# Reordered the units at the start of each stage and re-timed the row result chain on the scalar and vector engines

A Trainium2 kernel in raw Bass, reviewed for correctness before it was run.

## The reference

~~~python
import numpy as np
import jax
import jax.numpy as jnp
def _softmax(x, axis=-1):
    return jax.nn.softmax(x, axis=axis)
def _gelu(x):
    return jax.nn.gelu(x, approximate=True)
def _silu(x):
    return jax.nn.silu(x)
def _sigmoid(x):
    return jax.nn.sigmoid(x)
def _layernorm(x, axis=-1, eps=1e-05):
    m = jnp.mean(x, axis=axis, keepdims=True)
    v = jnp.var(x, axis=axis, keepdims=True)
    return (x - m) / jnp.sqrt(v + eps)
def _scatter_add(tgt, idx, src, axis=0):
    return tgt.at[idx].add(src)
def _segment_sum(src, seg, n):
    return jax.ops.segment_sum(src, seg, n)
kernel_name = 'mk_adj_preln_d2_adj_r2_2010b6'
def setup_inputs(seed: int=0):
    np.random.seed(seed)
    _w = jnp.asarray
    def _rec_inputs():
        import jax
        import jax.numpy as jnp
        _gk = jax.random.key(seed)
        x = -0.000929 + 1 * jax.random.normal(jax.random.fold_in(_gk, 1), (8192, 64), jnp.float32)
        _a = jax.random.bernoulli(jax.random.fold_in(_gk, 2), 0.000244141, (8192, 8192))
        _a = jnp.logical_or(_a, jnp.swapaxes(_a, -1, -2))
        _a = jnp.logical_or(_a, jnp.eye(8192, dtype=bool))
        _af = _a.astype(jnp.float32)
        _af = _af * jax.random.uniform(jax.random.fold_in(_gk, 3), (8192, 8192), jnp.float32, 0.05, 1)
        adj = _af
        return (x, adj)
    x, adj = _rec_inputs()
    def _L0_gnn_setup():
        import jax, jax.numpy as jnp
        import numpy as np
        P_DROP = 0.1
        key = jax.random.key(seed)
        k1, k2, k3 = jax.random.split(key, 3)
        N, D = (8192, 64)
        x = jax.random.normal(k1, (N, D), dtype=jnp.float32)
        adj = jax.random.uniform(k2, (N, N), dtype=jnp.float32)
        u = jax.random.uniform(k3, (N, D), dtype=jnp.float32)
        return {'x': x, 'adj': adj, 'u': u}
    _L0_gnn_all = _L0_gnn_setup()
    _L0_gnn_in = {k: v for k, v in _L0_gnn_all.items() if k in ('u',)}
    del _L0_gnn_all
    def _L1_gnn_setup():
        import jax, jax.numpy as jnp
        import numpy as np
        N = 8192
        F_IN = 64
        F_OUT = 64
        key = jax.random.key(seed)
        k1, k2, k3 = jax.random.split(key, 3)
        inp = jax.random.normal(k1, (N, F_IN), dtype=jnp.float32)
        adj = jax.random.uniform(k2, (N, N), dtype=jnp.float32)
        limit = np.sqrt(6.0 / (F_IN + F_OUT)).astype(np.float32)
        W = jax.random.uniform(k3, (F_IN, F_OUT), dtype=jnp.float32, minval=-limit, maxval=limit)
        b = jnp.zeros((F_OUT,), dtype=jnp.float32)
        return {'input': inp, 'adj': adj, 'W': W, 'b': b}
    _L1_gnn_all = _L1_gnn_setup()
    _L1_gnn_in = {k: v for k, v in _L1_gnn_all.items() if k in ('W', 'b')}
    del _L1_gnn_all
    return {'x': x, 'adj': adj, 'L0_gnn_u': _L0_gnn_in['u'], 'L1_gnn_W': _L1_gnn_in['W'], 'L1_gnn_b': _L1_gnn_in['b']}
def reference(x, adj, L0_gnn_u, L1_gnn_W, L1_gnn_b):
    import jax
    import jax.numpy as jnp
    def _L0_gnn_ref(x, adj, u):
        import jax, jax.numpy as jnp
        import numpy as np
        P_DROP = 0.1
        keep = (u >= P_DROP).astype(x.dtype)
        x_drop = x * keep / (1.0 - P_DROP)
        return jnp.matmul(adj, x_drop)
    def _L1_gnn_ref(input, adj, W, b):
        import jax, jax.numpy as jnp
        import numpy as np
        N = 8192
        F_IN = 64
        F_OUT = 64
        h = input @ W
        out = adj @ h + b
        return out
    h = jnp.maximum(_layernorm(x, axis=-1), 0.0)
    x = x + _L0_gnn_ref(h, adj, L0_gnn_u)
    h = jnp.maximum(_layernorm(x, axis=-1), 0.0)
    x = x + _L1_gnn_ref(h, adj, L1_gnn_W, L1_gnn_b)
    return x
_drawn_inputs = setup_inputs
def setup_inputs(seed=0):
    import zlib
    import numpy as np
    out = dict(_drawn_inputs(seed))
    spreads = {'L1_gnn_b': (0.0, 0.1)}
    factors = {}
    for name, (base, spread) in spreads.items():
        noise = np.random.default_rng([zlib.crc32(name.encode()), seed]).standard_normal(out[name].shape)
        drawn = base * np.exp(spread * noise) if base else spread * noise
        out[name] = jnp.asarray(drawn.astype(out[name].dtype))
    for name, factor in factors.items():
        out[name] = (out[name] * factor).astype(out[name].dtype)
    return out
~~~

## The kernel before

This version passed the check below.

~~~python
import concourse.bass as bass
from concourse import mybir
from contextlib import ExitStack
P = 128
N = 8192
D = 64
BLK = 512
BLOCKS = N // BLK
TILES = BLK // P
BAND = 2
SLOTS = 10
CHUNK_TILES = 2
CHUNKS = TILES // CHUNK_TILES
SPLIT_BUFS = 3
COPY_BUFS = 3
H2_BUFS = 3
SUM_BANKS = 6
ROW_BANKS = 2
LEAD = 5
LAST_STAGES = 2
GROUPS = [(0, 1), (1, 2)] + [(k, k + 2) for k in range(2, BLOCKS, 2)]
SCRATCH_SLOTS = 4
DROP = 0.1
EPS = 1e-05
class Unit:
    def __init__(self, kind, i, k):
        self.kind = kind
        self.unsplit = kind in ("plain", "both")
        self.i, self.k = i, k
class Sum:
    def __init__(self, kind, i):
        self.kind, self.i = kind, i
def order_of_units():
    units, row_end = [], {}
    seen = set()
    behind = []
    for s in range(BLOCKS + 1):
        split, whole, last = [], [], []
        if s < BLOCKS:
            split = [Unit("one", s, k) for k in range(s + BAND + 1, BLOCKS)]
            split += [Unit("one", s, k) for k in range(s, min(s + BAND + 1, BLOCKS))]
            whole = [Unit("both", s, k) for k in range(s)]
            whole, last = whole[:-1], whole[-1:]
            if s == 0:
                split = [Unit("plain" if k % 2 else "one", 0, k) for k in range(BLOCKS)]
        again = []
        for i in range(s - BAND - 1):
            if s >= BLOCKS - LAST_STAGES or i % 2 == s % 2:
                ks = [k for k in range(i + BAND + 1, s) if (i, k) not in seen]
                seen.update((i, k) for k in ks)
                again.append([Unit("two", i, k) for k in ks])
        kept = [[Unit("two", i, s - 1)] for i in range(max(0, s - 1 - BAND), s)] if s else []
        half = len(again) // 2
        second = kept[:1] + again[:half] + kept[1:2] + again[half:] + kept[2:]
        second = [q for q in second if q]
        if s == BLOCKS:
            for batch in behind + second:
                units += batch
            break
        now = second[:-1] if len(second) > 3 else second
        start = LEAD / (len(split) + len(whole) + len(now))
        mixed = [((n + 0.5) / len(split), [t]) for n, t in enumerate(split)]
        mixed += [(n / len(whole), [t]) for n, t in enumerate(whole)]
        mixed += [(start + (1 - start) * (n + 0.5) / len(now), batch) for n, batch in enumerate(now)]
        for batch in behind:
            units += batch
        for _, batch in sorted(mixed, key=lambda m: m[0]):
            units += batch
        units += last
        behind = second[len(now):]
        row_end[s] = max(n for n, t in enumerate(units) if t.i == s and t.kind != "two")
    return units, row_end
def plan():
    units, row_end = order_of_units()
    where = {}
    loads, sums = [], []
    last_use = {}
    for n, u in enumerate(units):
        u.n = n
        last_use[(u.i, u.k), u.kind == "two" and u.k > u.i + BAND] = n
    for n, u in enumerate(units):
        again = u.kind == "two" and u.k > u.i + BAND
        kept = u.kind == "two" and not again
        if kept:
            u.load = where[u.i, u.k]
        else:
            keep = u.kind in ("one", "plain") and u.k <= u.i + BAND
            load = {"i": u.i, "k": u.k, "last": last_use[(u.i, u.k), False] if keep else n, "index": len(loads)}
            loads.append(load)
            where[u.i, u.k] = u.load = load
    free = [-1] * (SLOTS - SCRATCH_SLOTS) + [BLOCKS] * SCRATCH_SLOTS
    holder = [None] * SLOTS
    uses = [0] * SLOTS
    for load in loads:
        slot = min(range(SLOTS), key=lambda q: free[q])
        load["slot"], load["before"] = slot, holder[slot]
        uses[slot] += 1
        load["arrived"] = 16 * uses[slot]
        load["scratch"] = slot >= SLOTS - SCRATCH_SLOTS and holder[slot] is None
        holder[slot], free[slot] = load, load["last"]
    chunks = unsplits = 0
    for u in units:
        u.first_chunk = chunks
        if u.unsplit:
            unsplits += 1
        else:
            chunks += CHUNKS
        u.chunks, u.unsplits = chunks, unsplits
    open_sums = {}
    for u in units:
        if u.kind == "two":
            key = ("band", u.i) if u.k <= u.i + BAND else ("batch", u.i)
        else:
            key = (u.kind, u.i)
        if key[0] == "batch" and key in open_sums and units[open_sums[key].last + 1] is not u:
            del open_sums[key]
        if key not in open_sums:
            open_sums[key] = Sum(*key)
            open_sums[key].first = u.n
            sums.append(open_sums[key])
        u.sum = open_sums[key]
        u.sum.last = u.n
    results = []
    for s in sums:
        if s.kind in ("one", "plain", "both"):
            s.at = row_end[s.i]
        else:
            s.at = s.last
    for s, at in row_end.items():
        results.append({"at": at, "row": s, "sums": [q for q in sums if q.kind in ("one", "plain", "both") and q.i == s]})
    results += [{"at": q.at, "row": None, "i": q.i, "sums": [q]} for q in sums if q.kind not in ("one", "plain", "both")]
    results.sort(key=lambda r: r["at"])
    copies = 0
    for n, r in enumerate(results):
        r["index"] = n
        for q in sorted(r["sums"], key=lambda q: q.last):
            q.copy = copies
            q.result = n
            copies += 1
    bank_free = [(-1, None)] * SUM_BANKS
    for q in sorted(sums, key=lambda q: q.first):
        bank = min(range(SUM_BANKS), key=lambda b: bank_free[b][0])
        q.bank, q.before = bank, bank_free[bank][1]
        assert bank_free[bank][0] < q.first, "more open sums than banks"
        bank_free[bank] = (q.at, q)
    return units, loads, results
def bass_gnn(nc, x, adj, u, w, b, out):
    f32, f32r = mybir.dt.float32, mybir.dt.float32r
    ALU, ACT, AX = mybir.AluOpType, mybir.ActivationFunctionType, mybir.AxisListType
    units, loads, results = plan()
    last_result_of = {}
    for r in results:
        last_result_of[r["row"] if r["row"] is not None else r["i"]] = r["index"]
    copied = {q.copy: q for r in results for q in r["sums"]}
    last_h2_use = {t.k: t for t in units if t.kind == "two"}
    with ExitStack() as ctx:
        def sb(name, shape, dt=f32):
            return ctx.enter_context(nc.sbuf_tensor(name, shape, dt))
        def sem(name):
            return ctx.enter_context(nc.semaphore(name))
        blocks = sb("blocks", [P, SLOTS, TILES * BLK])
        adj_hi = sb("adj_hi", [P, SPLIT_BUFS, CHUNK_TILES * BLK], f32r)
        adj_lo = sb("adj_lo", [P, SPLIT_BUFS, CHUNK_TILES * BLK], f32r)
        xd_split = sb("xd_split", [P, N // P, 2 * D], f32r)
        pair = sb("pair", [P, N // P, 2 * D])
        h2_split = sb("h2_split", [P, H2_BUFS, TILES, 2 * D], f32r)
        rows = sb("rows", [P, N // P, D])
        sums_sb = sb("sums_sb", [P, COPY_BUFS, BLK])
        fold = sb("fold", [P, D])
        fold_w = sb("fold_w", [P, D])
        pair_w = sb("pair_w", [P, 2 * D])
        bias = sb("bias", [P, D])
        eps = sb("eps", [P, 1])
        total = sb("total", [P, N // P])
        square = sb("square", [P, N // P])
        dev = sb("dev", [P, N // P])
        total2 = sb("total2", [P, TILES])
        square2 = sb("square2", [P, TILES])
        dev2 = sb("dev2", [P, TILES])
        centred2 = sb("centred2", [P, TILES, D])
        squares2 = sb("squares2", [P, TILES, D])
        scratch = blocks[:, SLOTS - SCRATCH_SLOTS:SLOTS, :].rearrange("p s n -> p (s n)")
        u_sb = scratch[:, 0:N // P * D].rearrange("p (t d) -> p t d", d=D)
        centred = scratch[:, N // P * D:2 * N // P * D].rearrange("p (t d) -> p t d", d=D)
        banks = ctx.enter_context(nc.psum_tensor("banks", [P, SUM_BANKS, BLK], f32))
        row_banks = ctx.enter_context(nc.psum_tensor("row_banks", [P, ROW_BANKS, BLK], f32))
        block_arrived = [sem(f"block_arrived{n}") for n in range(SLOTS)]
        x_arrived = [sem(f"x_arrived{n}") for n in range(len(GROUPS))]
        u_arrived = [sem(f"u_arrived{n}") for n in range(len(GROUPS))]
        weights_arrived = sem("weights_arrived")
        cleared = sem("cleared")
        constants = sem("constants")
        x_step = sem("x_step")
        warm = sem("warm")
        x_centred = sem("x_centred")
        x_squared = sem("x_squared")
        x_summed = sem("x_summed")
        x_dev = sem("x_dev")
        x_scale = sem("x_scale")
        keep_ready = sem("keep_ready")
        keep_scaled = sem("keep_scaled")
        xd_ready = sem("xd_ready")
        xd_hi_ready = sem("xd_hi_ready")
        xd_split_ready = sem("xd_split_ready")
        adj_hi_ready = sem("adj_hi_ready")
        adj_lo_ready = sem("adj_lo_ready")
        chunk_used = sem("chunk_used")
        unsplit_used = sem("unsplit_used")
        sum_copied = sem("sum_copied")
        result_ready = sem("result_ready")
        result_used = sem("result_used")
        h2_step = sem("h2_step")
        h2_summed = sem("h2_summed")
        h2_dev = sem("h2_dev")
        h2_ready = sem("h2_ready")
        stored = sem("stored")
        block = ctx.enter_context(nc.Block())
        def wait_sum_complete(eng, q):
            t = units[q.last]
            if t.unsplit:
                eng.wait_ge(unsplit_used, t.unsplits)
            else:
                eng.wait_ge(chunk_used, t.chunks)
        def tiles_of(k):
            return slice(k * TILES, (k + 1) * TILES)
        @block.sync
        def _(sp):
            t = slice(0, GROUPS[0][1] * TILES)
            sp.dma_start(rows[:, t, :], x[:, t, :]).then_inc(x_arrived[0], 16)
            sp.dma_start(u_sb[:, t, :], u[:, t, :]).then_inc(u_arrived[0], 16)
            for load in loads:
                before = load["before"]
                if before is not None:
                    t = units[before["last"]]
                    if t.unsplit:
                        sp.wait_ge(unsplit_used, t.unsplits)
                    else:
                        sp.wait_ge(adj_lo_ready, t.chunks)
                elif load["scratch"]:
                    sp.wait_ge(xd_ready, len(GROUPS))
                sp.dma_start(blocks[:, load["slot"], :], adj[load["i"] * BLOCKS + load["k"], :, :])\
                    .then_inc(block_arrived[load["slot"]], 16)
            order = sorted(range(BLOCKS), key=lambda i: last_result_of[i])
            for i in order:
                sp.wait_ge(result_used, last_result_of[i] + 1)
                sp.dma_start(out[:, tiles_of(i), :], rows[:, tiles_of(i), :]).then_inc(stored, 16)
            sp.wait_ge(stored, 16 * BLOCKS)
        @block.gpsimd
        def _(pool):
            nc.gpsimd.memset(eps[:, :], EPS).then_inc(cleared, 1)
            nc.gpsimd.memset(fold[:, :], 0.0).then_inc(cleared, 1)
            nc.gpsimd.memset(pair_w[:, :], 0.0).then_inc(cleared, 1)
            pool.wait_ge(cleared, 3)
            nc.gpsimd.affine_select(out=fold[:, :], in_=fold[:, :], compare_op=ALU.not_equal, fill=1.0,
                                    base=0, pattern=[[-1, D]], channel_multiplier=1).then_inc(cleared, 1)
            nc.gpsimd.affine_select(out=pair_w[:, 0:D], in_=pair_w[:, 0:D], compare_op=ALU.not_equal, fill=1.0,
                                    base=0, pattern=[[-1, D]], channel_multiplier=1).then_inc(cleared, 1)
            pool.wait_ge(cleared, 5)
            nc.gpsimd.affine_select(out=fold[:, :], in_=fold[:, :], compare_op=ALU.not_equal, fill=1.0,
                                    base=-D, pattern=[[-1, D]], channel_multiplier=1).then_inc(constants, 1)
            pool.dma_start(pair_w[D:P, D:2 * D], w).then_inc(weights_arrived, 16)
            pool.dma_start(fold_w[0:D, :], w).then_inc(weights_arrived, 16)
            pool.dma_start(fold_w[D:P, :], w).then_inc(weights_arrived, 16)
            pool.dma_start(bias[:, :], b.rearrange("(a n) -> a n", a=1).to_broadcast([P, D]))\
                .then_inc(weights_arrived, 16)
            for g, (k0, k1) in enumerate(GROUPS):
                t = slice(k0 * TILES, k1 * TILES)
                pool.wait_ge(u_arrived[g], 16)
                nc.gpsimd.tensor_scalar(u_sb[:, t, :], u_sb[:, t, :], DROP, 1.0 / (1.0 - DROP),
                                        ALU.is_ge, ALU.mult).then_inc(keep_ready, 1)
                pool.wait_ge(keep_ready, g + 1)
                pool.wait_ge(x_scale, g + 1)
                shape = [P, (k1 - k0) * TILES, D]
                nc.gpsimd.tensor_tensor(u_sb[:, t, :], u_sb[:, t, :], square[:, t].unsqueeze(2).to_broadcast(shape),
                                        ALU.mult).then_inc(keep_scaled, 1)
        @block.scalar
        def _(act):
            for g, (k0, k1) in list(enumerate(GROUPS))[1:]:
                t = slice(k0 * TILES, k1 * TILES)
                act.dma_start(rows[:, t, :], x[:, t, :]).then_inc(x_arrived[g], 16)
                act.dma_start(u_sb[:, t, :], u[:, t, :]).then_inc(u_arrived[g], 16)
            act.wait_ge(cleared, 1)
            def square_x(g):
                t = slice(GROUPS[g][0] * TILES, GROUPS[g][1] * TILES)
                act.wait_ge(x_centred, g + 1)
                nc.scalar.activation(pair[:, t, D:2 * D], centred[:, t, :], ACT.Square).then_inc(x_squared, 1)
            def deviation_x(g):
                t = slice(GROUPS[g][0] * TILES, GROUPS[g][1] * TILES)
                act.wait_ge(x_summed, g + 1)
                nc.scalar.activation(dev[:, t], square[:, t], ACT.Sqrt, bias=eps[:, 0:1], scale=1.0 / D)\
                    .then_inc(x_dev, 1)
            def xd_hi(g):
                t = slice(GROUPS[g][0] * TILES, GROUPS[g][1] * TILES)
                act.wait_ge(xd_ready, g + 1)
                nc.scalar.activation(xd_split[:, t, 0:D], pair[:, t, 0:D], ACT.Copy).then_inc(xd_hi_ready, 1)
            def split(t, chunks=range(CHUNKS)):
                act.wait_ge(block_arrived[t.load["slot"]], t.load["arrived"])
                for c in chunks:
                    n = t.first_chunk + c
                    if n >= SPLIT_BUFS:
                        act.wait_ge(chunk_used, n - SPLIT_BUFS + 1)
                    nc.scalar.activation(adj_hi[:, n % SPLIT_BUFS, :],
                                         blocks[:, t.load["slot"], c * CHUNK_TILES * BLK:(c + 1) * CHUNK_TILES * BLK],
                                         ACT.Copy).then_inc(adj_hi_ready, 1)
            def copy_out(r):
                for q in sorted(r["sums"], key=lambda q: q.copy):
                    wait_sum_complete(act, q)
                    if q.copy >= COPY_BUFS:
                        act.wait_ge(result_ready, copied[q.copy - COPY_BUFS].result + 1)
                    height = D if q.kind == "plain" else P
                    nc.scalar.activation(sums_sb[0:height, q.copy % COPY_BUFS, :], banks[0:height, q.bank, :], ACT.Copy)\
                        .then_inc(sum_copied, 1)
            def deviation(s):
                act.wait_ge(h2_summed, s + 1)
                nc.scalar.activation(dev2[:, :], square2[:, :], ACT.Sqrt, bias=eps[:, 0:1], scale=1.0 / D)\
                    .then_inc(h2_dev, 1)
            nc.scalar.activation(dev[:, 0:1], eps[:, 0:1], ACT.Sqrt).then_inc(warm, 1)
            act.wait_ge(warm, 1)
            for g in range(len(GROUPS) + 1):
                ahead = [t for t in units[:BLOCKS] if g and GROUP_OF[t.k] == g - 1 and not t.unsplit]
                for t in ahead:
                    split(t, [0])
                if g < len(GROUPS):
                    square_x(g)
                for t in ahead:
                    split(t, [1])
                if g < len(GROUPS):
                    deviation_x(g)
                if g:
                    xd_hi(g - 1)
            for t in units[BLOCKS:] + [None] * 3:
                at = t.n if t else at + 1
                if t and not t.unsplit:
                    split(t)
                for r in results:
                    if r["at"] + 1 == at:
                        copy_out(r)
                for r in results:
                    if r["at"] + 2 == at and r["row"] is not None:
                        deviation(r["row"])
        @block.vector
        def _(dve):
            steps = [0]
            def link(semaphore, instruction):
                steps[0] += 1
                instruction.then_inc(semaphore, 1)
                dve.wait_ge(semaphore, steps[0])
            def tiles_of_group(g):
                k0, k1 = GROUPS[g]
                return slice(k0 * TILES, k1 * TILES), [P, (k1 - k0) * TILES, D]
            def centre_x(g):
                t, shape = tiles_of_group(g)
                dve.wait_ge(x_arrived[g], 16)
                link(x_step, nc.vector.tensor_reduce(total[:, t], rows[:, t, :], AX.X, ALU.add))
                link(x_step, nc.vector.tensor_scalar(total[:, t], total[:, t], -1.0 / D, None, ALU.mult))
                nc.vector.tensor_tensor(centred[:, t, :], rows[:, t, :], total[:, t].unsqueeze(2).to_broadcast(shape),
                                        ALU.add).then_inc(x_centred, 1)
            def sum_squares_x(g):
                t, _ = tiles_of_group(g)
                dve.wait_ge(x_squared, g + 1)
                nc.vector.tensor_reduce(square[:, t], pair[:, t, D:2 * D], AX.X, ALU.add).then_inc(x_summed, 1)
            def scale_x(g):
                t, _ = tiles_of_group(g)
                dve.wait_ge(x_dev, g + 1)
                nc.vector.reciprocal(square[:, t], dev[:, t]).then_inc(x_scale, 1)
            def drop_x(g):
                t, _ = tiles_of_group(g)
                dve.wait_ge(keep_scaled, g + 1)
                nc.vector.scalar_tensor_tensor(out=pair[:, t, 0:D], in0=centred[:, t, :], scalar=0.0,
                                               in1=u_sb[:, t, :], op0=ALU.max, op1=ALU.mult).then_inc(xd_ready, 1)
            def xd_lo(g):
                t, _ = tiles_of_group(g)
                dve.wait_ge(xd_hi_ready, g + 1)
                nc.vector.tensor_tensor(xd_split[:, t, D:2 * D], pair[:, t, 0:D], xd_split[:, t, 0:D].bitcast(f32),
                                        ALU.subtract).then_inc(xd_split_ready, 1)
            def split(t, chunks=range(CHUNKS)):
                for c in chunks:
                    n = t.first_chunk + c
                    dve.wait_ge(adj_hi_ready, n + 1)
                    nc.vector.tensor_tensor(adj_lo[:, n % SPLIT_BUFS, :],
                                            blocks[:, t.load["slot"], c * CHUNK_TILES * BLK:(c + 1) * CHUNK_TILES * BLK],
                                            adj_hi[:, n % SPLIT_BUFS, :].bitcast(f32), ALU.subtract)\
                        .then_inc(adj_lo_ready, 1)
            h2_steps = [0]
            def link2(instruction):
                h2_steps[0] += 1
                instruction.then_inc(h2_step, 1)
                dve.wait_ge(h2_step, h2_steps[0])
            def row_of_layer_1(r):
                s = r["row"]
                shape = [P, TILES, D]
                mine = rows[:, tiles_of(s), :]
                bank = row_banks[:, r["index"] % ROW_BANKS, :].rearrange("p (t e) -> p t e", e=2 * D)
                dve.wait_ge(result_ready, r["index"] + 1)
                link2(nc.vector.tensor_tensor(mine, mine, bank[:, :, 0:D], ALU.add))
                link2(nc.vector.tensor_reduce(total2[:, :], mine, AX.X, ALU.add))
                link2(nc.vector.tensor_scalar(total2[:, :], total2[:, :], -1.0 / D, None, ALU.mult))
                link2(nc.vector.tensor_tensor(centred2[:, :, :], mine, total2[:, :].unsqueeze(2).to_broadcast(shape),
                                              ALU.add))
                link2(nc.vector.tensor_tensor(squares2[:, :, :], centred2[:, :, :], centred2[:, :, :], ALU.mult))
                nc.vector.tensor_reduce(square2[:, :], squares2[:, :, :], AX.X, ALU.add).then_inc(h2_summed, 1)
                if s > 0:
                    link2(nc.vector.tensor_tensor(mine, mine, bank[:, :, D:2 * D], ALU.add))
                dve.wait_ge(weights_arrived, 64)
                nc.vector.tensor_tensor(mine, mine, bias[:, :].unsqueeze(1).to_broadcast(shape), ALU.add)\
                    .then_inc(result_used, 1)
                dve.wait_ge(h2_dev, s + 1)
                link2(nc.vector.reciprocal(square2[:, :], dev2[:, :]))
                h2 = pair[:, tiles_of(s), D:2 * D]
                split_h2 = h2_split[:, s % H2_BUFS, :, :]
                link2(nc.vector.scalar_tensor_tensor(
                    out=h2, in0=centred2[:, :, :], scalar=0.0,
                    in1=square2[:, :].unsqueeze(2).to_broadcast(shape), op0=ALU.max, op1=ALU.mult))
                if s >= H2_BUFS:
                    dve.wait_ge(chunk_used, last_h2_use[s - H2_BUFS].chunks)
                link2(nc.vector.tensor_copy(split_h2[:, :, 0:D], h2))
                nc.vector.tensor_tensor(split_h2[:, :, D:2 * D], h2, split_h2[:, :, 0:D].bitcast(f32),
                                        ALU.subtract).then_inc(h2_ready, 1)
            def part_of_layer_2(r):
                mine = rows[:, tiles_of(r["i"]), :]
                bank = row_banks[:, r["index"] % ROW_BANKS, 0:TILES * D].rearrange("p (t d) -> p t d", d=D)
                dve.wait_ge(result_ready, r["index"] + 1)
                if r["index"] >= 1:
                    dve.wait_ge(result_used, r["index"])
                nc.vector.tensor_tensor(mine, mine, bank, ALU.add).then_inc(result_used, 1)
            for g in range(len(GROUPS) + 1):
                ahead = [t for t in units[:BLOCKS] if g and GROUP_OF[t.k] == g - 1 and not t.unsplit]
                if g < len(GROUPS):
                    centre_x(g)
                if g:
                    scale_x(g - 1)
                for t in ahead:
                    split(t, [0])
                if g < len(GROUPS):
                    sum_squares_x(g)
                if g:
                    drop_x(g - 1)
                for t in ahead:
                    split(t, [1])
                if g:
                    xd_lo(g - 1)
            for t in units[BLOCKS:] + [None] * 3:
                at = t.n if t else at + 1
                if t and not t.unsplit:
                    split(t)
                for r in results:
                    if r["at"] + 2 == at:
                        if r["row"] is not None:
                            row_of_layer_1(r)
                        else:
                            part_of_layer_2(r)
        @block.tensor
        def _(pe):
            def multiply(t):
                q = t.sum
                bank = banks[:, q.bank, :]
                first, last = t.n == q.first, t.n == q.last
                if first and q.before is not None:
                    pe.wait_ge(sum_copied, q.before.copy + 1)
                if t.kind == "one" and t.i == 0:
                    pe.wait_ge(xd_split_ready, GROUP_OF[t.k] + 1)
                if t.kind == "plain":
                    pe.wait_ge(xd_ready, GROUP_OF[t.k] + 1)
                if t.kind in ("both", "two"):
                    pe.wait_ge(h2_ready, t.k + 1)
                if t.unsplit:
                    pe.wait_ge(block_arrived[t.load["slot"]], t.load["arrived"])
                    width = D if t.kind == "plain" else 2 * D
                    for j in range(TILES):
                        done = nc.tensor.matmul(bank[0:width, :], pair[:, t.k * TILES + j, 0:width],
                                                blocks[:, t.load["slot"], j * BLK:(j + 1) * BLK],
                                                start=first and j == 0, stop=last and j == TILES - 1)
                    done.then_inc(unsplit_used, 1)
                    return
                for c in range(CHUNKS):
                    n = t.first_chunk + c
                    pe.wait_ge(adj_lo_ready, n + 1)
                    for jj in range(CHUNK_TILES):
                        j = c * CHUNK_TILES + jj
                        if t.kind == "one":
                            features = xd_split[:, t.k * TILES + j, :]
                        else:
                            features = h2_split[:, t.k % H2_BUFS, j, :]
                        cols = slice(jj * BLK, (jj + 1) * BLK)
                        nc.tensor.matmul(bank, features, adj_hi[:, n % SPLIT_BUFS, cols],
                                         start=first and j == 0, stop=False)
                        done = nc.tensor.matmul(bank, features, adj_lo[:, n % SPLIT_BUFS, cols],
                                                start=False, stop=last and j == TILES - 1)
                    done.then_inc(chunk_used, 1)
            def transpose_out(r):
                if r["index"] == 0:
                    pe.wait_ge(constants, 1)
                    pe.wait_ge(cleared, 5)
                    pe.wait_ge(weights_arrived, 64)
                if r["index"] >= ROW_BANKS:
                    pe.wait_ge(result_used, r["index"] - ROW_BANKS + 1)
                for q in r["sums"]:
                    pe.wait_ge(sum_copied, q.copy + 1)
                bank = row_banks[:, r["index"] % ROW_BANKS, :]
                of = {q.kind: sums_sb[:, q.copy % COPY_BUFS, :] for q in r["sums"]}
                for j in range(TILES):
                    cols = slice(j * P, (j + 1) * P)
                    if r["row"] is None:
                        [only] = of.values()
                        done = nc.tensor.matmul(bank[:, j * D:(j + 1) * D], only[:, cols], fold_w[:, :],
                                                start=True, stop=True)
                    else:
                        at = j * 2 * D
                        if "both" in of:
                            nc.tensor.matmul(bank[:, at:at + 2 * D], of["both"][:, cols], pair_w[:, :],
                                             start=True, stop=False)
                        if "plain" in of:
                            nc.tensor.matmul(bank[:, at:at + D], of["plain"][0:D, cols], fold[0:D, :],
                                             start=True, stop=False)
                        done = nc.tensor.matmul(bank[:, at:at + D], of["one"][:, cols], fold[:, :],
                                                start=len(of) == 1, stop=True)
                done.then_inc(result_ready, 1)
            for t in units + [None] * 3:
                at = t.n if t else at + 1
                if t:
                    multiply(t)
                for r in results:
                    if r["at"] + 1 == at:
                        transpose_out(r)
GROUP_OF = {k: g for g, (k0, k1) in enumerate(GROUPS) for k in range(k0, k1)}
def kernel(x, adj, L0_gnn_u, L1_gnn_W, L1_gnn_b):
    import numpy as np
    import concourse.bacc as bacc
    from concourse.bass_utils import run_bass_kernel_spmd
    def by_partition(a):
        return np.ascontiguousarray(np.asarray(a).reshape(N // P, P, D).transpose(1, 0, 2))
    blocks = np.ascontiguousarray(
        np.asarray(adj).reshape(BLOCKS, BLK, BLOCKS, TILES, P).transpose(0, 2, 4, 3, 1)
    ).reshape(BLOCKS * BLOCKS, P, TILES * BLK)
    arrays = {"x": by_partition(x), "adj": blocks, "u": by_partition(L0_gnn_u),
              "w": np.ascontiguousarray(L1_gnn_W), "b": np.ascontiguousarray(L1_gnn_b)}
    nc = bacc.Bacc("TRN2", target_bir_lowering=False, num_devices=1)
    args = [nc.dram_tensor(f"in_{name}", a.shape, mybir.dt.from_np(a.dtype), kind="ExternalInput").ap()
            for name, a in arrays.items()]
    out = nc.dram_tensor("out", (P, N // P, D), mybir.dt.float32, kind="ExternalOutput").ap()
    bass_gnn(nc, *args, out)
    r = run_bass_kernel_spmd(nc, [{f"in_{name}": a for name, a in arrays.items()}], core_ids=[0])
    return np.ascontiguousarray(r.results[0]["out"].transpose(1, 0, 2)).reshape(N, D)
~~~

## The change

The change gives the layer-1 row chain (residual add, layernorm, h2 split) more room before the vector engine has to run it. It now runs `CHAIN = 3` units after the row's last unit instead of two, so the engine can continue splitting adjacency chunks while the row is copied out and transposed. To keep the tensor engine fed meanwhile, each stage opens with up to `FIRST_WHOLE = 2` unsplit "both" units, which use h2 rows that are already finished. The layer-2 partial sums keep their two-unit delay, and the drain loops grow to four trailing steps.

~~~diff
--- before.py
+++ after.py
@@ -15,9 +15,11 @@
 COPY_BUFS = 3
 H2_BUFS = 3
 SUM_BANKS = 6
 ROW_BANKS = 2
+CHAIN = 3
 LEAD = 5
+FIRST_WHOLE = 2
 LAST_STAGES = 2
 GROUPS = [(0, 1), (1, 2)] + [(k, k + 2) for k in range(2, BLOCKS, 2)]
 SCRATCH_SLOTS = 4
 DROP = 0.1
@@ -42,8 +44,9 @@
             whole = [Unit("both", s, k) for k in range(s)]
             whole, last = whole[:-1], whole[-1:]
             if s == 0:
                 split = [Unit("plain" if k % 2 else "one", 0, k) for k in range(BLOCKS)]
+        first, whole = whole[:FIRST_WHOLE], whole[FIRST_WHOLE:]
         again = []
         for i in range(s - BAND - 1):
             if s >= BLOCKS - LAST_STAGES or i % 2 == s % 2:
                 ks = [k for k in range(i + BAND + 1, s) if (i, k) not in seen]
@@ -57,12 +60,13 @@
             for batch in behind + second:
                 units += batch
             break
         now = second[:-1] if len(second) > 3 else second
-        start = LEAD / (len(split) + len(whole) + len(now))
+        start = max(0, LEAD - len(first)) / (len(split) + len(whole) + len(now))
         mixed = [((n + 0.5) / len(split), [t]) for n, t in enumerate(split)]
         mixed += [(n / len(whole), [t]) for n, t in enumerate(whole)]
         mixed += [(start + (1 - start) * (n + 0.5) / len(now), batch) for n, batch in enumerate(now)]
+        units += first
         for batch in behind:
             units += batch
         for _, batch in sorted(mixed, key=lambda m: m[0]):
             units += batch
@@ -327,17 +331,17 @@
                 if g < len(GROUPS):
                     deviation_x(g)
                 if g:
                     xd_hi(g - 1)
-            for t in units[BLOCKS:] + [None] * 3:
+            for t in units[BLOCKS:] + [None] * 4:
                 at = t.n if t else at + 1
                 if t and not t.unsplit:
                     split(t)
                 for r in results:
                     if r["at"] + 1 == at:
                         copy_out(r)
                 for r in results:
-                    if r["at"] + 2 == at and r["row"] is not None:
+                    if r["at"] + CHAIN == at and r["row"] is not None:
                         deviation(r["row"])
         @block.vector
         def _(dve):
             steps = [0]
@@ -438,18 +442,17 @@
                 for t in ahead:
                     split(t, [1])
                 if g:
                     xd_lo(g - 1)
-            for t in units[BLOCKS:] + [None] * 3:
+            for t in units[BLOCKS:] + [None] * 4:
                 at = t.n if t else at + 1
                 if t and not t.unsplit:
                     split(t)
                 for r in results:
-                    if r["at"] + 2 == at:
-                        if r["row"] is not None:
-                            row_of_layer_1(r)
-                        else:
-                            part_of_layer_2(r)
+                    if r["row"] is not None and r["at"] + CHAIN == at:
+                        row_of_layer_1(r)
+                    if r["row"] is None and r["at"] + 2 == at:
+                        part_of_layer_2(r)
         @block.tensor
         def _(pe):
             def multiply(t):
                 q = t.sum
@@ -514,9 +517,9 @@
                                              start=True, stop=False)
                         done = nc.tensor.matmul(bank[:, at:at + D], of["one"][:, cols], fold[:, :],
                                                 start=len(of) == 1, stop=True)
                 done.then_inc(result_ready, 1)
-            for t in units + [None] * 3:
+            for t in units + [None] * 4:
                 at = t.n if t else at + 1
                 if t:
                     multiply(t)
                 for r in results:
~~~

## The check

The check is the build for the chip, then a run in the instruction-level simulator with its race detector on. The run must end, and the outputs must be finite and agree with the reference within bounds. The ways it can end:

A. it passes
B. a data race: two accesses to the same memory (SBUF, PSUM or DRAM) that nothing orders, a PSUM bank conflict among them
C. a semaphore race: a wait that different increments can meet, or an increment or clear that is not ordered with a wait and can change what the wait sees
D. deadlock or hang: instructions wait on each other for ever, whether the build finds the cycle, the simulator stops, or the run times out
E. NaN or inf turns up in an output or on the way
F. wrong values: finite, but they differ from the reference by more than the check allows
G. a read of memory that was never written or still holds another tile's data, or an access out of bounds
H. the build refuses the kernel: no space, an operand or instruction that the hardware rules do not allow, or a check of the builder such as low-precision accumulation
I. the chip stops the program with an error

## The review, before the run

**Most at risk: the wait from h2 back to the tensor engine.** `multiply` waits `pe.wait_ge(h2_ready, t.k + 1)`. Row s ends at unit A = `row_end[s]`. Its h2 is now produced at vector step A+3, after that step's `split(t)`. The scalar engine reaches `deviation` at step A+3 as well, after that step's `split` and `copy_out`. If the tensor engine needs h2(s) before unit A+3, both engines must get through step A+3 while it is stopped.

**Stages 1 to 15.**
- Stage 1 has no `first` units. Its only user of h2(0) in the mix is `two(0,0)`, about ten split units in.
- Stage 3 has two `first` units and four splits before `two(0,2)`, so h2(2) is needed at A+7.
- Stage 15 has two `first` units, the behind unit `two(13,13)` and two "both" units. h2(14) is needed at A+6.
- All of these lie at or beyond A+3, so they are safe.

**Final stage, s = 16.** Here `whole` is empty, so `first` is empty and nothing pads the start.
- The stage emits `behind + second`. `behind` is the single unit `two(14,14)`, and `second` begins with `kept[:1]` = `two(13,15)`, then `two(0,15)`.
- There are 256 one/plain/both units. Of the "two" units, 119 come before row 15 ends, so A = 374.
- Unit 375 is `two(14,14)`, unit 376 is `two(13,15)` and unit 377 is `two(0,15)`.
- Unit 376 needs `h2_ready >= 16`, which comes only from `row_of_layer_1` for row 15. That now runs at step 377; before the change it ran at step 376.

**Chunk counts.** 128 "one" units and 119 "two" units have been split so far, which is 494 chunks.
- Unit 375 owns chunks 494 and 495, unit 376 owns 496 and 497, unit 377 owns 498 and 499.
- With the tensor engine stopped at unit 376, `chunk_used` stays at 496.
- The scalar split of chunk 499 waits for `n - SPLIT_BUFS + 1` = 497, so it never proceeds.
- The vector engine, in `split` of unit 377, waits for `adj_hi_ready` = 500 and never reaches row 15.
- The cycle is closed: tensor waits on `h2_ready`, vector on `adj_hi_ready`, scalar on `chunk_used`.
- The old timing needed only chunk 497, whose wait is for 495, and unit 375 supplies that.

**A second cycle at the same place.** `two(13,15)` closes the band sum of row 13, so its `at` is 376. The scalar engine runs `copy_out` for it at step 377, before `deviation(15)`. `wait_sum_complete` there needs unit 376 finished, and unit 376 waits for h2(15). A larger `SPLIT_BUFS` alone would not clear the hang.

**Checked and found safe.**
- Order of `result_used`: a row at A and a part at A+1 both fall on step A+3, and the loop over sorted `results` takes the row first. A part at A cannot exist, since a row's last unit is never a "two" unit.
- Drain: four trailing steps cover the delay of three.
- `row_banks`: a transpose still waits `result_used >= index - ROW_BANKS + 1` before overwriting a bank.
- Sum banks: "one", "both", at most three bands and one batch make six, so the assertion holds.
- Slots: about seven kept blocks plus the streaming one fit in ten, and `plan` recomputes the waits from the new order.
- `h2_split`: the wait on `last_h2_use[s - H2_BUFS].chunks` refers to units already issued by row s's end.
- `dev2`, `square2`, `centred2`: rows end many units apart, and `h2_summed` and `h2_dev` order the two engines.
- Numerics, shapes and matmul `start` flags are untouched.

The place that deserves the least trust is the join between row 15 and the last stage, where the padding is absent.

Chances: A 3%, B 2%, C 1%, D 92%, E 0%, F 1%, G 0%, H 1%, I 0%.

Forecast: D.

## The result

The version deadlocked.

~~~text
DeadlockException: Deadlock detected!
simulate(): machine quiescent with 14 timeline(s) still parked — deadlock:
  core 0 I-2490: parked on SemWait { wait: SyncWait { sync_type: semaphore, id: 145, ant_name: Some("chunk_used"), wait_mode: sem_ge_imm, wait_value: Some(497), wait_reg: None }, receive_overhead_ns: 8 }
  core 0 I-2492: parked on DeviceAcquire { device: Engine { engine: Activation, component: WAIT_STAGE }, role: OTHER, parts: DeviceParts { mask: 65535, mode: 0 } }
  core 0 I-4306: parked on SemWait { wait: SyncWait { sync_type: semaphore, id: 143, ant_name: Some("adj_hi_ready"), wait_mode: sem_ge_imm, wait_value: Some(500), wait_reg: None }, receive_overhead_ns: 7 }
  core 0 I-4308: parked on DeviceAcquire { device: Engine { engine: DVE, component: WAIT_STAGE }, role: OTHER, parts: DeviceParts { mask: 65535, mode: 0 } }
  core 0 I-4310: parked on DeviceAcquire { device: Engine { engine: DVE, component: WAIT_STAGE }, role: OTHER, parts: DeviceParts { mask: 65535, mode: 0 } }
  core 0 I-4312: parked on DeviceAcquire { device: Engine { engine: DVE, component: WAIT_STAGE }, role: OTHER, parts: DeviceParts { mask: 65535, mode: 0 } }
  core 0 I-4314: parked on DeviceAcquire { device: Engine { engine: DVE, component: WAIT_STAGE }, role: OTHER, parts: DeviceParts { mask: 65535, mode: 0 } }
  core 0 I-4316: parked on DeviceAcquire { device: Engine { engine: DVE, component: WAIT_STAGE }, role: OTHER, parts: DeviceParts { mask: 65535, mode: 0 } }
  core 0 I-4318: parked on DeviceAcquire { device: Engine { engine: DVE, component: WAIT_STAGE }, role: OTHER, parts: DeviceParts { mask: 65535, mode: 0 } }
  core 0 I-4319: parked on DeviceAcquire { device: Engine { engine: DVE, component: WAIT_STAGE }, role: OTHER, parts: DeviceParts { mask: 65535, mode: 0 } }
  core 0 I-4321: parked on DeviceAcquire { device: Engine { engine: DVE, component: WAIT_STAGE }, role: OTHER, parts: DeviceParts { mask: 65535, mode: 0 } }
  core 0 I-733: parked on SemWait { wait: SyncWait { sync_type: semaphore, id: 144, ant_name: Some("adj_lo_ready"), wait_mode: sem_ge_imm, wait_value: Some(500), wait_reg: None }, receive_overhead_ns: 0 }
  core 0 I-8482: parked on SemWait { wait: SyncWait { sync_type: semaphore, id: 153, ant_name: Some("h2_ready"), wait_mode: sem_ge_imm, wait_value: Some(16), wait_reg: None }, receive_overhead_ns: 12 }
  core 0 I-8781: parked on SemWait { wait: SyncWait { sync_type: semaphore, id: 96, ant_name: Some("barrier_Pool_Activation_PE_DVE_SP_gather"), wait_mode: sem_ge_imm, wait_value: Some(4), wait_reg: None }, receive_overhead_ns: 8 }
[cut]
~~~

## The repair

A later version passed the same check. Against the failing version:

~~~diff
--- before.py
+++ after.py
@@ -134,6 +134,9 @@
         results.append({"at": at, "row": s, "sums": [q for q in sums if q.kind in ("one", "plain", "both") and q.i == s]})
     results += [{"at": q.at, "row": None, "i": q.i, "sums": [q]} for q in sums if q.kind not in ("one", "plain", "both")]
     results.sort(key=lambda r: r["at"])
+    taken = 0
+    for r in results:
+        taken = r["taken"] = max(taken, r["at"] + (2 if r["row"] in (None, BLOCKS - 1) else CHAIN))
     copies = 0
     for n, r in enumerate(results):
         r["index"] = n
@@ -340,7 +343,7 @@
                     if r["at"] + 1 == at:
                         copy_out(r)
                 for r in results:
-                    if r["at"] + CHAIN == at and r["row"] is not None:
+                    if r["taken"] == at and r["row"] is not None:
                         deviation(r["row"])
         @block.vector
         def _(dve):
@@ -448,10 +451,11 @@
                 if t and not t.unsplit:
                     split(t)
                 for r in results:
-                    if r["row"] is not None and r["at"] + CHAIN == at:
-                        row_of_layer_1(r)
-                    if r["row"] is None and r["at"] + 2 == at:
-                        part_of_layer_2(r)
+                    if r["taken"] == at:
+                        if r["row"] is not None:
+                            row_of_layer_1(r)
+                        else:
+                            part_of_layer_2(r)
         @block.tensor
         def _(pe):
             def multiply(t):
~~~

## Which parts matter

Each of these was run through the same check:

- only the part of the repair at lines 137 to 137 (from `copies = 0`) of the failing version: deadlocked, as before
- the repair without its part at lines 343 to 343 (from `if r["at"] + CHAIN == at and r["row"] is not None:`) of the failing version: deadlocked, as before
- the repair without its part at lines 451 to 454 (from `if r["row"] is not None and r["at"] + CHAIN == at:`) of the failing version: deadlocked, as before

## Why

The fault is the pair of `r["at"] + CHAIN == at` tests on the scalar and vector engines, applied with `CHAIN = 3` to row 15 as to every other row. In the last stage the tensor engine needs that row's h2 only two units after the row ends.

**Positions.** The 256 "one", "plain" and "both" units and 119 "two" units come up to the end of row 15, so its `at` is 374. At s = 16 `whole` is empty, so no "both" unit is available as padding. The tail therefore runs:
- unit 375, `two(14,14)`, chunks 494 and 495;
- unit 376, `two(13,15)`, chunks 496 and 497;
- unit 377, `two(0,15)`, chunks 498 and 499.

**Code order on each engine.**
- Tensor: unit 375, then `transpose_out` for row 15, then unit 376. That unit opens with `pe.wait_ge(h2_ready, t.k + 1)`, which is 16. No earlier unit has k = 15 and needs h2.
- Vector: `split` of unit 376, `split` of unit 377, and only then `row_of_layer_1` for row 15, which makes the sixteenth `h2_ready` increment.
- Scalar: `split` of unit 376, `split` of unit 377, then `copy_out` of the row-13 band sum, then `deviation(15)`.

**The cycle.**
- Tensor stops before unit 376, so `chunk_used` is 496.
- Scalar may split chunk 498, which needs 496. For chunk 499 it waits for `n - SPLIT_BUFS + 1` = 497.
- Vector waits for `adj_hi_ready` = 500 for that chunk, ahead of the row code that tensor is waiting for.

The tool prints these three waits: `chunk_used` 497, `adj_hi_ready` 500 and `h2_ready` 16. The wait on `adj_lo_ready` 500 is, by the code, the sync engine reusing the slot of unit 377. It is a victim. The entries parked on `WAIT_STAGE` are queued behind.

**Repair.** The effective term is `2 if r["row"] in (None, BLOCKS - 1) else CHAIN`, once both engines test `r["taken"] == at`. Row 15 then falls on step 376, after `split` of chunk 497. That chunk needs `chunk_used` 495, and unit 375 brings the count to 496. Vector can therefore make h2(15) while tensor waits at unit 376. This cures the cycle, because it changes the order of work and leaves the waits in place.

The part runs show that the computation of `taken` alone is not enough and that both engine parts are needed; each partial repair deadlocked. A repair without the computation was not run, but by the code both tests read `taken`.
- With only the computation of `taken`, nothing reads it.
- Without the scalar part, vector enters row 15 at step 376 and waits for `h2_dev`. Scalar still stands at chunk 499, before `deviation(15)`.
- Without the vector part, scalar waits in `deviation(15)` for `h2_summed`, while vector is held in `split` of unit 377.

The parked waits of those runs are not printed, so the last two orders are read from the code.

**What plays no part.** By the code, `max(taken, ...)` changes no step here: a part's `at` is never a row's `at`, so the next part is due at A+3 or later anyway (not run alone). `FIRST_WHOLE` reorders units inside stages but does not move unit 374 or the tail. `CHAIN = 3` without `FIRST_WHOLE` was not run.

**Not settled.** Whether a larger `SPLIT_BUFS` with the failing timing would still hang is not run. By the code it would: scalar's `copy_out` of the sum ending at unit 376 also stands before `deviation(15)`.

## On a chip

It would very probably hang on a chip too. The cycle consists of semaphore waits written in the kernel, and the Trainium skill's "Debugging Trainium Hangs" lists an unsatisfiable set of semaphore waits among the causes of a kernel hang. Its "TensorE: Matmul & The Clock Gate" says that scalar and vector queues are strict FIFO and that matmuls stay in program order, so no engine would step past its wait; no chip run is shown.

## The review in hindsight

The review was right, in both the letter and the mechanism. The deciding step was to go past the padded stages to s = 16, see that "`whole` is empty, so `first` is empty and nothing pads the start", and then count units and chunks there. Its numbers, `h2_ready` 16, `chunk_used` 497 and `adj_hi_ready` 500, are the ones the tool printed.

It also checked why the old timing passed: "needed only chunk 497, whose wait is for 495, and unit 375 supplies that". That is the timing to which the repair returns row 15.

The second cycle it described, through `copy_out` of row 13's band sum, follows from the code. The run does not test it, because scalar parks earlier, at chunk 499.

No real flaw affects the result. Slot use was only estimated ("about seven kept blocks"); the repaired version passes with that allocation unchanged.

## What to carry to other kernels

When a change delays a producer's step in a hand-written schedule, find the earliest consumer in every stage, above all the last one, where the work that serves as padding may be gone. Write out each engine's code order around that point and compare the buffers that must be released first with those the stopped consumer has already freed. When a delay is shared by several engines, check a change to it on each of them: here, moving row 15 on only one of scalar and vector still deadlocked.
